# Attention layer with rotary embedding, followed by a routed mixture of experts

A Trainium2 kernel in raw Bass, and a series of changes to it. Each change is traced through the code, then its result is given.

The kernel runs 16 batches of 256 tokens through normalization, projection, rotary embedding, attention, a shared expert and top-4 routing, and then runs blocks of 128 routed tokens through their experts. `plan` sorts all stage steps into one `order`, and each of the five engine programs walks that list, issuing its own part of every step. Most products are formed from float32r high and low parts in three passes, and many results leave PSUM through ScalarE (high part) and VectorE (low part). Buffers are fixed SBUF tensors reused modulo small counts, and DRAM scratch holds the stacked queries and keys, the routed rows and three accumulators. Only the counting semaphores order one engine or DMA against another, with most waits written as a number derived from the batch or block index.

## The inputs

The reference program's inputs, by name, type and shape:

~~~text
L0_attn_x: float32 [16, 256, 256]
L0_attn_Wqkv: float32 [256, 768]
L0_attn_Wo: float32 [256, 256]
L0_ffn_Wg: float32 [16, 256]
L0_ffn_W1: float32 [16, 176, 256]
L0_ffn_W3: float32 [16, 176, 256]
L0_ffn_W2: float32 [16, 256, 176]
L0_ffn_Ws1: float32 [352, 256]
L0_ffn_Ws3: float32 [352, 256]
L0_ffn_Ws2: float32 [256, 352]
~~~

## The kernel

This version passes the check below. Parts that the changes do not touch are left out, as marked.

~~~python
from contextlib import ExitStack
import concourse.bass as bass
from concourse import mybir
F32 = mybir.dt.float32
F32R = mybir.dt.float32r
BF16 = mybir.dt.bfloat16
I32 = mybir.dt.int32
U32 = mybir.dt.uint32
ALU = mybir.AluOpType
ACT = mybir.ActivationFunctionType
AX = mybir.AxisListType
P = 128
B, S, D = 16, 256, 256
H, HD = 16, 16
PAIRS = HD // 2
TPB = S // P
KT = D // P
T = B * S
NT = T // P
E, TOPK = 16, 4
G, TOPG = 4, 2
I = 176
IC = 88
NC_E = I // IC
SI = 352
NC_S = SI // IC
EPS = 1e-5
VW = 32
HALVES = (slice(0, H // 2), slice(H // 2, H))
SLOT = HD
SLOTS = 3
KB = SLOTS * SLOT
HI_SLOTS, LO_SLOT = ((0, 1), (0, 2)), (2, 1)
ODD, MAXROW = 64, 112
UNITS, PASS = 6, 3
TOKEN = D + E
ROW = D + E + 4
NACC = 3
WE = KT * SI + NC_E * D
NEG = -1e30
CAP = T + P
NBLK = T * TOPK // P + E - 1
NX, NV, NPT, NXN = 5, 3, 2, 4
LOADS = 4
NXB, NYB, NST, NW = 6, 6, 4, 10
NF, TF = 8, 4
PASSES = ((0, 0), (0, 1), (1, 0))
class Waits:
    def __init__(self, eng):
        self.eng, self.reached = eng, {}
    def wait_ge(self, sem, value):
        if value > self.reached.get(id(sem), 0):
            self.eng.wait_ge(sem, value)
            self.reached[id(sem)] = value
STAGES = {
    "attend": ((2.13, 2.82), 19, 20),
    "maxima": ((1.2, 2.08), 19, 19),
    "project": ((0, 0.673), 18, 23),
    "mix": ((2.85, 3.9), 22, 23),
    "shared": ((4.092, 4.97), 16, 17),
    "route": ((5.023, 6.4), 39, 39),
    "load": ((-1, -0.99), 1, 1),
}
TAKES = {
    "project": {7: ["xT"], 10: ["q0"], 12: ["q1"], 15: ["v"]},
    "maxima": {**{k: [f"m{k}"] for k in range(UNITS)}, 7: ["mT0"],
               **{9 + k: [f"m{UNITS + k}"] for k in range(UNITS)}, 16: ["mT1"]},
    "mix": {0: ["o0"], 1: ["o1"], 6: ["oT"], 10: ["wo"], 20: ["x2T"]},
    "shared": {0: ["u00"], 3: ["u10", "h00"], 5: ["u01"], 6: ["h10"], 8: ["u11", "h01"], 11: ["h11", "y0"],
# ... lines 70 to 72 left out
GIVES = {
# ... lines 74 to 78 left out
               13: ["h11"], 15: ["y1"]},
    "route": {21: ["rank"]},
}
def plan():
    runs = [[b + start, (end - start) / steps, stage, b, n]
            for b in range(B) for stage, ((start, end), steps, n) in STAGES.items() if stage != "load" or b >= 2]
    runs += [[0, 0.3 / 10, "load_wqkv", 0, 7], [0.1, 3.4 / 19, "setup", 0, 19],
             [B - 1 + 2.799, 3.12 / 60, "experts", 0, 1000]]
    live = [[start, i, step, stage, b, n, 0] for i, (start, step, stage, b, n) in enumerate(runs)]
    idle, order, bank, last, done = [0, 1, 2, 3, 4], [], {}, [None] * 5, set()
    while live:
        run = min(live)
        _, _, step, stage, b, n, k = run
        run[0] += step
        gives, takes = GIVES.get(stage, {}).get(k, []), TAKES.get(stage, {}).get(k, [])
        if len(idle) + len(gives) < len(takes):
            continue
        if stage == "experts":
            more = "attend" if k < EXPERT_STEPS[0] else "mix" if k < EXPERT_STEPS[1] else "shared"
            if (more, B - 1) not in done:
                continue
        if stage == "setup" and k == 1 and ("load_wqkv", 0) not in done:
            continue
        order.append((stage, b, k))
        for name in gives:
            idle.append(bank[stage, b, name][0])
        for name in takes:
            i = idle.pop(0)
            bank[stage, b, name] = (i, last[i])
            last[i] = (stage, b, name)
        run[6] += 1
        if run[6] == (n if stage != "experts" else EXPERT_STEPS[2]):
            done.add((stage, b))
            live.remove(run)
    return order, bank, last
ON_ATTEND, ON_MIX = 9, 12
EXPERT_STEPS = (5 * ON_ATTEND, 5 * ON_MIX, 5 * ON_MIX + 1)
def layer_kernel(nc, a, out):
    ctx = ExitStack()
    with ctx:
        part1 = ExitStack()
        def sb(name, shape, dt, scope=None):
            return (scope or ctx).enter_context(nc.sbuf_tensor(name, shape, dt))
        def sb1(name, shape, dt):
            return sb(name, shape, dt, part1)
        def sem(name):
            return ctx.enter_context(nc.semaphore(name))
        def sems(name, n):
            return [sem(f"{name}{i}") for i in range(n)]
        qk_scr = nc.dram_tensor("qk_scr", (B, 2, SLOTS, 2, P, S), F32).ap()
        rows_scr = nc.dram_tensor("rows_scr", (E * CAP, ROW), F32).ap()
        acc_scr = [nc.dram_tensor(f"acc_scr{i}", (T + P, D), F32).ap() for i in range(NACC)]
        bank = [ctx.enter_context(nc.psum_tensor(f"bank{i}", [P, 512], F32)) for i in range(8)]
        SCORES, OUT = (5, 6), 7
# ... lines 133 to 154 left out
        off_t = sb("off_t", [P, NBLK], I32)
        def pair(name, shape, scope=part1):
            return [sb(f"{name}_{p}", shape, F32R, scope) for p in ("hi", "lo")]
        wqkv = pair("wqkv", [P, KT, 3 * D])
# ... lines 159 to 214 left out
        part2 = ExitStack()
        def sb2(name, shape, dt):
            return sb(name, shape, dt, part2)
        st = [sb2(f"st{i}", [P, WE], F32) for i in range(NST)]
        wexp = sb2("wexp", [P, E * 2 * WE], F32R)
        xb = [sb2(f"xb{i}", [P, ROW], F32) for i in range(NXB)]
        xbT = [pair(f"xbT{i}", [P, KT, P], part2) for i in range(2)]
        silu = sb2("silu", [P, I], F32)
        up = [sb2(f"up{i}", [P, I], F32) for i in range(2)]
        upT = [pair(f"upT{i}", [IC, NC_E, P], part2) for i in range(2)]
        yb = [sb2(f"yb{i}", [P, D], F32) for i in range(NYB)]
        picked = sb2("picked", [P, E], F32)
        weight = [sb2(f"weight{i}", [P, 1], F32) for i in range(NW)]
        token = [sb2(f"token{i}", [P, 1], I32) for i in range(NW)]
        part2.close()
        part3 = ExitStack()
# ... lines 231 to 238 left out
        d_base = sems("d_base", 2)
        d_rows = sems("d_rows", NXN)
        d_xb = sems("d_xb", NXB)
        d_add = sems("d_add", NACC)
        d_acc = sems("d_acc", NF)
        d_out = sems("d_out", NF)
        s_const, s_identb = sem("s_const"), sem("s_identb")
        s_stats, s_aggr, s_veps, s_rstd, s_shift, s_norm = (
            sems(f"s_{x}", 2) for x in ("stats", "aggr", "veps", "rstd", "shift", "norm"))
        (s_xn_turned, s_xT_hi, s_xT, s_qk, s_v, s_rope_ab, s_rope_sub, s_rope_add, s_vhat, s_qk_hi,
         s_qk_lo) = (sem(f"s_{x}") for x in ("xn_turned", "xT_hi", "xT", "qk", "v", "rope_ab", "rope_sub",
                                             "rope_add", "vhat", "qk_hi", "qk_lo"))
        s_raw, s_max, s_max_turned, s_nmax_hi, s_nmax = (
# ... lines 252 to 266 left out
             "xb_turned", "tok", "picked", "xbT_hi", "xbT", "weight", "hidden", "silu", "up", "up_turned", "upT_hi",
             "upT", "y", "yb", "part", "sum"))
        ROUTE = 22
        PICKED, PLACED = 18, 20
        TAB_OFF, TAB_ROW, TAB_PICKS = 11, 14, 15
        FILLED = 17 + NXN + 2 * NV
        CONSTS = FILLED + 4
        order, at_bank, last_in = plan()
        def given_back(stage, b, name):
            if stage == "project":
                return {"xT": (s_xT, b + 1), "q0": (s_rope_ab, 2 * b + 1), "q1": (s_rope_ab, 2 * b + 2),
                        "v": (s_vhat, b + 1)}[name]
            if stage == "maxima":
                half = int(name[2:]) if name[1] == "T" else 0
                return (s_nmax, 2 * b + half + 1) if name[1] == "T" else (s_max, 2 * UNITS * b + int(name[1:]) + 1)
            if stage == "mix":
                return {"o0": (s_o, 2 * b + 1), "o1": (s_o, 2 * b + 2), "oT": (s_oTn, b + 1), "wo": (s_x1, b + 1),
                        "x2T": (s_x2T, b + 1)}[name]
            if stage == "shared":
                i = int(name[1])
                if name[0] == "y":
                    return s_base[i], b + 1
                return (s_hid if name[0] == "u" else s_hidT)[i], 2 * b + int(name[2]) + 1
            return s_route, ROUTE * b + PLACED
        def of_bank(stage, b, name):
            return bank[at_bank[stage, b, name][0]]
# ... lines 293 to 297 left out
        def exact_sum(e, dst, src):
            with nc.allow_low_precision(reason="sums of whole numbers that the type holds exactly"):
                return e.tensor_reduce(dst, src, AX.X, ALU.add)
        def bc(ap, shape):
            return ap.to_broadcast(shape)
        def weight_views(name, dst, rows):
            k, n = dst[0].shape[1], dst[0].shape[2]
            return (wstage[0:rows, 0:k * n].rearrange("p (k n) -> p k n", k=k),
                    a[name].rearrange("(k p) n -> p k n", p=rows))
        WEIGHTS = (("wqkv", wqkv, P), ("wo", wo, P), ("wsg", wsg, P), ("ws2", ws2, IC))
# ... lines 308 to 310 left out
        def pair_of(head):
            return 4 * (head // 8) + head % 4
        def score_unit(n):
            return (0, 2 * n, 2) if n < 2 else (1, 0, 4)
        def sync_program(e):
            w = Waits(e)
            def load_x(b):
                if b >= NX:
                    w.wait_ge(s_x1, b - NX + 1)
                e.dma_start(x_in[b % NX][:], a["x"][b].rearrange("(i p) d -> p i d", p=P)).then_inc(d_x[b % NX], 16)
            def zero_sums():
                w.wait_ge(s_const, 2)
                for i in range(NACC):
                    first = T if i == 0 else 0
                    rows = acc_scr[i][first:T + P].rearrange("(n p) d -> p n d", p=P)
                    n = (T + P - first) // P
                    e.dma_start(rows, zero[:, 0:D].rearrange("p (o d) -> p o d", o=1).to_broadcast([P, n, D])
                                ).then_inc(d_zero, 16)
            def load_weights(i):
                w.wait_ge(s_w, i)
                dst, src = weight_views(*WEIGHTS[i])
                e.dma_start(dst, src).then_inc(d_stage, 16)
            def project(b, k):
                if k in (14, 18):
                    send(b, (k - 14) // 4)
                elif k in (19, 22):
                    stack(b, (k - 19) // 3)
# ... lines 338 to 341 left out
                    e.dma_start(qk_scr[b, qk, slot].rearrange("r w t -> w r t"), ropeds[0][:, qk, :, :].bitcast(F32)
                                ).then_inc(d_scr[qk], 16)
                w.wait_ge(s_qk_lo, 2 * b + qk + 1)
                e.dma_start(qk_scr[b, qk, LO_SLOT[qk]].rearrange("r w t -> w r t"),
                            ropeds[1][:, qk, :, :].bitcast(F32)).then_inc(d_scr[qk], 16)
            def stack(b, half):
                w.wait_ge(s_const, FILLED + 2 * (b % 2) + 2)
                w.wait_ge(s_scores, 4 * PASS * (b - 2) + 2 * PASS * (half + 1))
                for qk in range(2):
                    w.wait_ge(d_scr[qk], 48 * (b + 1))
                    rows = qk_scr[b, qk].rearrange("s r (p h) t -> (s r p) h t", h=H)
                    for quad in range(2):
                        first = 8 * half + 4 * quad
                        to = (first, 4 * half)[qk]
                        e.dma_start((qst, kst)[qk][b % 2][ODD * quad:ODD * quad + KB, to:to + 4, :].bitcast(F32),
                                    rows[:, first:first + 4, :]).then_inc(d_stack[b % 2][half], 16)
            def maxima(b, k):
                if k not in (9, 18):
# ... lines 360 to 365 left out
            def shared(b, k):
                if k != 16:
                    return
                w.wait_ge(s_base[0], b + 1)
                w.wait_ge(s_base[1], b + 1)
                e.dma_start(acc_scr[0][b * S:(b + 1) * S].rearrange("(i p) d -> p i d", p=P), base[b % 2][:]
                            ).then_inc(d_base[b % 2], 16)
            def load_expert(x):
                w.wait_ge(s_wexp, x - NST + 1)
                e.dma_start(st[x % NST][:], a["wexp"][x]).then_inc(d_w[x % NST], 16)
            def load_experts(k):
                if k == 0:
# ... lines 378 to 392 left out
                if k % 5 == 0:
                    if x in (ON_ATTEND,):
                        load_expert(x)
                    if x + 1 < last:
                        load_expert(x + 1)
            load_x(0)
            load_x(1)
            e.dma_start(cos_t[:], a["rope_cos"]).then_inc(d_const, 16)
            e.dma_start(sin_t[:], a["rope_sin"]).then_inc(d_const, 16)
            for stage, b, k in order:
                if stage == "project":
                    project(b, k)
                elif stage == "maxima":
                    maxima(b, k)
                elif stage == "shared":
                    shared(b, k)
                elif stage == "load":
                    load_x(b)
                    if b == 3:
                        zero_sums()
                elif stage == "load_wqkv" and k == 0:
                    load_weights(0)
                elif stage == "setup" and k in (1, 7, 13):
                    load_weights(1 + (k - 1) // 6)
                elif stage == "experts":
                    load_experts(k)
            w.wait_ge(s_tab, 1)
            for x, reg in enumerate(load_registers(e, "tail", tail[0:1, 0:E])):
                at = e.snap(reg, min_val=0, max_val=E * CAP - P)
                e.dma_start(rows_scr[bass.ds(at, P), :], zero[:]).then_inc(d_tail, 16)
            for x in range(min(ON_MIX + NST, E), E):
                load_expert(x)
# ... lines 425 to 435 left out
            for i in range(NACC):
                w.wait_ge(d_add[i], 16 * ((NBLK - i + NACC - 1) // NACC))
            for done in (s_y, s_yb, s_upT, s_weight):
                w.wait_ge(done, NBLK)
# ... lines 440 to 450 left out
        def tensor_program(e):
            w = Waits(e)
            def product(region, stationary, moving, contraction):
                n = 3 * contraction
                for j in range(n):
                    k, (s, m) = j // 3, PASSES[j % 3]
                    ins = e.matmul(region, stationary(s, k), moving(m, k), start=(j == 0), stop=(j == n - 1),
                                   skip_group_check=True)
                return ins
# ... lines 460 to 465 left out
            def project(b, k):
                if k == 7:
                    w.wait_ge(s_norm[0], 2 * b + 2)
                    w.wait_ge(s_const, 6)
                    turn(free_bank(w, "project", b, "xT"), xn).then_inc(s_xn_turned)
                elif k in (10, 12):
                    qk = (k - 10) // 2
                    ps = free_bank(w, "project", b, f"q{qk}")
                    w.wait_ge(s_xT, b + 1)
                    w.wait_ge(s_w, 1)
                    for two in range(2):
                        col = (2 * qk + two) * P
                        ins = product(ps[:, two * S:(two + 1) * S], lambda s, k: wqkv[s][:, k, col:col + P],
                                      lambda m, k: xT[m][:, k, :], KT)
                    ins.then_inc(s_qk)
                elif k == 15:
                    ps = free_bank(w, "project", b, "v")
                    for i in range(TPB):
                        ins = product(ps[:, i * D:(i + 1) * D], lambda s, k: xT[s][:, k, i * P:(i + 1) * P],
                                      lambda m, k: wqkv[m][:, k, 2 * D:3 * D], KT)
                    ins.then_inc(s_v)
            def raw_scores(b, j):
                half, h, n, i = maxima_unit(j)
# ... lines 489 to 584 left out
            def shared(b, k):
                if k in (3, 8):
                    gate_up(b, 1, (k - 3) // 5)
                elif k in (6, 11):
                    turn_hid(b, 1, (k - 6) // 5)
                elif k == 14:
                    down(b, 1)
                if k in (0, 5):
                    gate_up(b, 0, k // 5)
                elif k in (3, 8):
                    turn_hid(b, 0, (k - 3) // 5)
                elif k == 11:
                    down(b, 0)
            def route(b, k):
                if k != 20:
                    return
                ps = free_bank(w, "route", b, "rank")
                w.wait_ge(s_route, ROUTE * b + PICKED)
                w.wait_ge(s_chosen, b)
                w.wait_ge(s_const, 15)
                for dst, left, right, start, stop in (
                        (0, before_b[:], picks[:, 0, :], True, False), (0, ones_b[:], chosen[:], False, True),
                        (1, before_b[:], picks[:, 1, :], False, False), (1, ones_b[:], picks[:, 0, :], False, False),
                        (1, ones_b[:], chosen[:], False, True)):
                    ins = e.matmul(ps[:, dst * E:(dst + 1) * E], left, right, start=start, stop=stop,
                                   skip_group_check=True)
                ins.then_inc(s_ranked)
            for stage, b, k in order:
                if stage == "project":
# ... lines 614 to 640 left out
            def fetch_weights(j):
                w.wait_ge(s_tab, TAB_OFF)
                for i, reg in enumerate(load_registers(e, "offset", off_t[0:1, j:min(j + LOADS, NBLK)])):
                    at[j + i] = e.snap(reg, min_val=0, max_val=(E - 1) * 2 * WE)
            def weights(j, m, first, n, rows):
                return wexp[0:rows, bass.ds(at[j] + m * WE + first, n)]
            def turn_rows(j):
# ... lines 648 to 652 left out
                for k in range(KT):
                    ins = e.transpose(ps[:, k * P:(k + 1) * P], xb[j % NXB][:, k * P:(k + 1) * P], ident[:])
                ins.then_inc(s_xb_turned)
            def hidden(j):
                ps = bank[(2, 3)[j % 2]]
                w.wait_ge(s_xbT, j + 1)
                w.wait_ge(s_wexp, E)
                w.wait_ge(s_up, j - 1)
                product(ps[:, 0:SI], lambda s, k: xbT[j % 2][s][:, k, :], lambda m, k: weights(j, m, k * SI, SI, P), KT
                        ).then_inc(s_hidden)
                if j + 1 < NBLK and (j + 1) % LOADS == 0:
                    fetch_weights(j + 1)
            def turn_hidden(j):
                ps = bank[(4, 5)[j % 2]]
                w.wait_ge(s_up, j + 1)
                w.wait_ge(s_upT, j - 1)
                w.wait_ge(s_exp, 4 * PASS * B)
                for c in range(NC_E):
                    ins = e.transpose(ps[0:IC, c * P:(c + 1) * P], up[j % 2][:, c * IC:(c + 1) * IC], ident[:])
                ins.then_inc(s_up_turned)
            def result(j):
                ps = bank[(6, 7)[j % 2]]
                w.wait_ge(s_upT, j + 1)
                w.wait_ge(s_yb, j - 1)
                w.wait_ge(s_oT, 4 * B)
                product(ps[:, 0:D], lambda s, k: upT[j % 2][s][:, k, :],
                        lambda m, k: weights(j, m, KT * SI + k * D, D, IC), NC_E).then_inc(s_y)
            fetch_weights(0)
            for s in range(NBLK + 3):
                if s < NBLK:
                    turn_rows(s)
                if 0 <= s - 1 < NBLK:
                    hidden(s - 1)
# ... lines 686 to 689 left out
        def scalar_program(e):
# ... lines 691 to 697 left out
            def project(b, k):
                if k == 6:
                    w.wait_ge(s_shift[0], b + 1)
                    w.wait_ge(s_xn_turned, b)
                    w.wait_ge(d_x[b % NX], 16 * (b // NX + 1))
                    norm(b, 0, x_in[b % NX], xn)
                elif k == 8:
                    w.wait_ge(s_xn_turned, b + 1)
                    w.wait_ge(s_v, b)
                    e.activation(xT[0][:], view4(of_bank("project", b, "xT")), ACT.Copy).then_inc(s_xT_hi)
                elif k == 17:
                    w.wait_ge(s_v, b + 1)
                    w.wait_ge(s_const, FILLED)
                    w.wait_ge(s_pv, 4 * (b - NV) + 4)
                    ps = of_bank("project", b, "v")
                    e.activation(vhat[b % NV][:, :, :, 0:HD],
                                 ps[:, 0:TPB * D].rearrange("p (i h d) -> p i h d", i=TPB, h=H), ACT.Copy
                                 ).then_inc(s_vhat)
                elif k in (13, 16):
                    qk = (k - 13) // 3
                    w.wait_ge(s_rope_sub, 2 * b + qk + 1)
                    w.wait_ge(s_rope_add, 2 * b + qk + 1)
                    w.wait_ge(d_scr[qk], 48 * b)
                    e.activation(ropeds[0][:, qk, :, :], roped[:, qk, :, :], ACT.Copy).then_inc(s_qk_hi)
            def maxima(b, k):
                if k not in (8, 17):
# ... lines 724 to 730 left out
            def copy_out(b, g):
                w.wait_ge(s_pv, 4 * b + g + 1)
                w.wait_ge(s_o_turned, 2 * (b - 2) + 2)
                e.activation(oT[b % 2][:, g, :], bank[OUT][:, 0:S], ACT.Copy).then_inc(s_oT)
            def attend(b, k):
                g, r = divmod(k, 4)
# ... lines 737 to 754 left out
            def mix(b, k):
                if k == 7:
                    w.wait_ge(s_oTn_turned, b + 1)
                    w.wait_ge(s_wo, b)
                    e.activation(oTn[0][:], view4(of_bank("mix", b, "oT")), ACT.Copy).then_inc(s_oTn_hi)
                elif k == 19:
                    w.wait_ge(s_shift[1], b + 1)
# ... lines 762 to 765 left out
                elif k == 21:
                    w.wait_ge(s_x2_turned, b + 1)
                    w.wait_ge(s_gate_up[0], 2 * (b - 2) + 2)
                    w.wait_ge(s_gate_up[1], 2 * (b - 2) + 2)
                    e.activation(x2T[b % 2][0][:], view4(of_bank("mix", b, "x2T")), ACT.Copy).then_inc(s_x2T_hi)
            def gate(b, i, f):
                ps = of_bank("shared", b, f"u{i}{f}")
# ... lines 773 to 775 left out
                if f == 0:
                    w.wait_ge(s_route, ROUTE * (b - 2) + 5)
                    e.activation(lg[b % 2][:, i, :], ps[:, 2 * I:2 * I + E], ACT.Copy).then_inc(s_lg[i])
            def hid_hi(b, i, f):
                ps = of_bank("shared", b, f"h{i}{f}")
# ... lines 781 to 783 left out
                e.activation(hidT[i][0][:, 2 * f:2 * f + 2, :],
                             ps[0:IC, 0:2 * P].rearrange("p (c t) -> p c t", c=2), ACT.Copy).then_inc(s_hidT_hi[i])
            def shared(b, k):
                if k in (4, 9):
                    gate(b, 1, (k - 4) // 5)
                elif k in (7, 12):
                    hid_hi(b, 1, (k - 7) // 5)
                if k in (1, 6):
                    gate(b, 0, (k - 1) // 5)
                elif k in (4, 9):
                    hid_hi(b, 0, (k - 4) // 5)
            def route(b, k):
                if k == 2:
                    w.wait_ge(s_route, ROUTE * b + 2)
                    e.activation(lg[b % 2][:], lg[b % 2][:], ACT.Exp).then_inc(s_lexp)
            def weights_hi(i):
                dst, view = WEIGHTS[i][1], weight_views(*WEIGHTS[i])[0]
                w.wait_ge(d_stage, 16 * (i + 1))
                e.activation(dst[0][:], view, ACT.Copy).then_inc(s_w_hi)
            def expert_hi(x):
                w.wait_ge(d_w[x % NST], 16 * (x // NST + 1))
                e.activation(wexp[:, 2 * x * WE:(2 * x + 1) * WE], st[x % NST][:], ACT.Copy).then_inc(s_wexp_hi)
            for stage, b, k in order:
                if stage == "project":
                    project(b, k)
                elif stage == "maxima":
                    maxima(b, k)
                elif stage == "attend":
                    attend(b, k)
                elif stage == "mix":
                    mix(b, k)
                elif stage == "shared":
                    shared(b, k)
                elif stage == "route":
                    route(b, k)
                elif stage == "load_wqkv" and k == 4:
                    weights_hi(0)
                elif stage == "setup" and k in (5, 11, 17):
                    weights_hi(1 + (k - 5) // 6)
                elif stage == "experts" and k < EXPERT_STEPS[1] and k % 5 == 3:
                    if k > EXPERT_STEPS[0]:
                        w.wait_ge(s_x2T, B)
# ... lines 826 to 841 left out
            def turned_hi(j):
                w.wait_ge(s_xb_turned, j + 1)
                w.wait_ge(s_hidden, j - 1)
                e.activation(xbT[j % 2][0][:], bank[(0, 1)[j % 2]][:, 0:KT * P].rearrange("p (k t) -> p k t", k=KT),
                             ACT.Copy).then_inc(s_xbT_hi)
            def hidden(j):
                w.wait_ge(s_hidden, j + 1)
                w.wait_ge(s_up, j)
                e.activation(silu[:], bank[(2, 3)[j % 2]][:, 0:I], ACT.Silu).then_inc(s_silu)
            def hidden_hi(j):
                w.wait_ge(s_up_turned, j + 1)
                w.wait_ge(s_y, j - 1)
                e.activation(upT[j % 2][0][:],
                             bank[(4, 5)[j % 2]][0:IC, 0:NC_E * P].rearrange("p (c t) -> p c t", c=NC_E), ACT.Copy
                             ).then_inc(s_upT_hi)
            def result(j):
                w.wait_ge(s_y, j + 1)
                w.wait_ge(s_weight, j + 1)
                if j >= NYB:
                    w.wait_ge(d_add[(j - NYB) % NACC], 16 * ((j - NYB) // NACC + 1))
                e.activation(yb[j % NYB][:], bank[(6, 7)[j % 2]][:, 0:D], ACT.Copy, scale=weight[j % NW][:]
                             ).then_inc(s_yb)
# ... lines 864 to 878 left out
        def vector_program(e):
            w = Waits(e)
            def lo_of(pair_, src):
                return e.tensor_tensor(pair_[1], src, pair_[0].bitcast(F32), ALU.subtract)
            def view4(ps):
                return ps[:, 0:KT * S].rearrange("p (k s) -> p k s", k=KT)
            def moments(b, which, src, k):
# ... lines 886 to 895 left out
                elif k == 5:
                    w.wait_ge(s_rstd[which], b + 1)
                    e.scalar_tensor_tensor(out=shift[which][:], in0=mv[which][:, :, 0], scalar=-1.0,
                                           in1=rstd[which][:], op0=ALU.mult, op1=ALU.mult).then_inc(s_shift[which])
            def project(b, k):
                if k == 0:
                    w.wait_ge(d_x[b % NX], 16 * (b // NX + 1))
                if k == 5:
                    w.wait_ge(s_xn_turned, b)
                if k < 6:
                    moments(b, 0, x_in[b % NX], k)
                elif k == 9:
                    w.wait_ge(s_xT_hi, b + 1)
                    lo_of([u[:] for u in xT], view4(of_bank("project", b, "xT"))).then_inc(s_xT)
                elif k in (11, 14):
                    qk = (k - 11) // 3
                    both = of_bank("project", b, f"q{qk}")[:, 0:2 * S].rearrange("p (r s) -> p r s", r=2)
                    w.wait_ge(s_qk, 2 * b + qk + 1)
                    w.wait_ge(d_const, 32)
                    w.wait_ge(s_rope_sub, 2 * b + qk)
                    w.wait_ge(s_rope_add, 2 * b + qk)
                    for dst, table in ((rope_a, cos_t), (rope_b, sin_t)):
                        ins = e.tensor_tensor(dst[:], both, bc(table[:].rearrange("p (o s) -> p o s", o=1), [P, 2, S]),
                                              ALU.mult)
                    ins.then_inc(s_rope_ab)
                elif k in (15, 17):
                    qk = (k - 15) // 2
                    w.wait_ge(s_qk_hi, 2 * b + qk + 1)
                    w.wait_ge(d_scr[qk], 48 * b)
                    lo_of([u[:, qk, :, :] for u in ropeds], roped[:, qk, :, :]).then_inc(s_qk_lo)
            def maximum(b, j):
                half, h, n, i = maxima_unit(j)
# ... lines 928 to 993 left out
            def shared(b, k):
                if k in (5, 10):
                    gated(b, 1, (k - 5) // 5)
                elif k in (8, 13):
                    hid_lo(b, 1, (k - 8) // 5)
                elif k == 15:
                    add_base(b, 1)
                if k in (2, 7):
                    gated(b, 0, (k - 2) // 5)
                elif k in (5, 10):
                    hid_lo(b, 0, (k - 5) // 5)
                elif k == 12:
                    add_base(b, 0)
            def route(b, k):
# ... lines 1008 to 1053 left out
                elif k == 12:
                    w.wait_ge(s_route, at + 11)
                    e.tensor_tensor(mview, by_group, bc(gsel[:].rearrange("p i (g o) -> p i g o", o=1),
                                                        [P, TPB, G, E // G]), ALU.mult).then_inc(s_route)
                elif k == 13:
                    w.wait_ge(s_route, at + 12)
# ... lines 1060 to 1083 left out
                elif k == 19:
                    w.wait_ge(s_route, at + 18)
                    w.wait_ge(s_token, b + 1)
                    e.tensor_tensor(x2[:, :, D:D + E], score[:], picks[:], ALU.mult).then_inc(s_route)
                elif k == 21:
                    w.wait_ge(s_ranked, b + 1)
# ... lines 1090 to 1093 left out
                elif k == 22:
                    w.wait_ge(s_route, at + 20)
                    e.tensor_tensor(placed[:], onehot[:], bc(place[:].rearrange("p i (k e) -> p i k e", k=1), full2),
                                    ALU.mult).then_inc(s_route)
                elif k == 23:
                    w.wait_ge(s_route, at + 21)
# ... lines 1100 to 1102 left out
            def weights_lo(i):
                dst, view = WEIGHTS[i][1], weight_views(*WEIGHTS[i])[0]
                w.wait_ge(s_w_hi, i + 1)
                lo_of([u[:] for u in dst], view).then_inc(s_w)
            def expert_lo(x):
                w.wait_ge(s_wexp_hi, x + 1)
                lo_of([wexp[:, (2 * x + m) * WE:(2 * x + m + 1) * WE] for m in range(2)], st[x % NST][:]
                      ).then_inc(s_wexp)
            w.wait_ge(s_const, 6)
            e.tensor_copy(ident_b[:], ident[:]).then_inc(s_identb)
            for stage, b, k in order:
                if stage == "project":
                    project(b, k)
                elif stage == "maxima":
                    maxima(b, k)
                elif stage == "mix":
                    mix(b, k)
                elif stage == "shared":
                    shared(b, k)
                elif stage == "route":
                    route(b, k)
                elif stage == "load_wqkv" and k == 5:
                    weights_lo(0)
                elif stage == "setup" and k in (6, 12, 18):
                    weights_lo(1 + (k - 6) // 6)
                elif stage == "experts" and k < EXPERT_STEPS[1] and k % 5 == 4:
                    expert_lo(k // 5)
            cb, eb = bank[0], bank[1]
            w.wait_ge(s_tab_pe, 1)
            e.tensor_tensor(tail[:], cb[0:1, 0:E], region[0:1, :], ALU.add).then_inc(s_tab)
            e.tensor_scalar(nblk_i[:], cb[0:E, P:2 * P], P / 2 - 0.5, 1.0 / P, ALU.add, ALU.mult).then_inc(s_tab)
            w.wait_ge(s_tab, 2)
            e.tensor_copy(nblk[:], nblk_i[:]).then_inc(s_tab)
# ... lines 1136 to 1138 left out
            w.wait_ge(s_tab, 5)
            e.tensor_scalar(wrap[:], blk[:], total[:], total[:], ALU.is_ge, ALU.mult).then_inc(s_tab)
            e.tensor_scalar(beyond[:], blk[:], total[:], None, ALU.is_ge).then_inc(s_tab)
            w.wait_ge(s_tab, 7)
# ... lines 1143 to 1147 left out
            w.wait_ge(s_tab, 10)
            e.tensor_scalar(off_t[:], expert[:], float(2 * WE), None, ALU.mult).then_inc(s_tab)
            e.tensor_tensor(row_f[:], blk[:], eb[:, NBLK:2 * NBLK], ALU.subtract).then_inc(s_tab)
            w.wait_ge(s_tab, 12)
            e.tensor_scalar(row_f[:], row_f[:], float(P), None, ALU.mult).then_inc(s_tab)
            w.wait_ge(s_tab, 13)
            e.scalar_tensor_tensor(out=row_t[:], in0=expert[:], scalar=float(CAP), in1=row_f[:], op0=ALU.mult,
# ... lines 1155 to 1161 left out
            def gathered(j):
                x = xb[j % NXB]
                w.wait_ge(d_xb[j % NXB], 16 * (j // NXB + 1))
                if j >= NW:
                    w.wait_ge(d_add[(j - NW) % NACC], 16 * ((j - NW) // NACC + 1))
                e.tensor_copy(token[j % NW][:], x[:, TOKEN:TOKEN + 1].bitcast(I32)).then_inc(s_tok)
                w.wait_ge(s_tab, TAB_PICKS)
                w.wait_ge(s_weight, j)
                e.scalar_tensor_tensor(out=picked[:], in0=iota_e[:], scalar=picks_of[:, j:j + 1], in1=x[:, D:D + E],
                                       op0=ALU.is_equal, op1=ALU.mult).then_inc(s_picked)
                w.wait_ge(s_xbT_hi, j + 1)
                lo_of([u[:] for u in xbT[j % 2]],
                      bank[(0, 1)[j % 2]][:, 0:KT * P].rearrange("p (k t) -> p k t", k=KT)).then_inc(s_xbT)
                w.wait_ge(s_picked, j + 1)
                w.wait_ge(s_yb, j - NW + 1)
                e.tensor_reduce(weight[j % NW][:], picked[:], AX.X, ALU.add).then_inc(s_weight)
            def hidden(j):
                w.wait_ge(s_silu, j + 1)
                w.wait_ge(s_up_turned, j - 1)
                e.tensor_tensor(up[j % 2][:], silu[:], bank[(2, 3)[j % 2]][:, I:SI], ALU.mult).then_inc(s_up)
            def hidden_lo(j):
                w.wait_ge(s_upT_hi, j + 1)
                lo_of([u[:] for u in upT[j % 2]],
                      bank[(4, 5)[j % 2]][0:IC, 0:NC_E * P].rearrange("p (c t) -> p c t", c=NC_E)).then_inc(s_upT)
            def sum_of(f):
                w.wait_ge(s_part, f + 1)
                e.tensor_tensor(acc[f][0][:], acc[f][0][:], acc[f][1][:], ALU.add).then_inc(s_sum)
            for s in range(NBLK + 2):
                if s < NBLK:
                    gathered(s)
# ... lines 1192 to 1195 left out
            for f in range(NF):
                w.wait_ge(d_acc[f], 16 * NACC)
                e.tensor_tensor(acc[f][1][:], acc[f][1][:], acc[f][2][:], ALU.add).then_inc(s_part)
                if f:
                    sum_of(f - 1)
            sum_of(NF - 1)
        def gpsimd_program(e):
            w = Waits(e)
            exact = dict(allow_small_or_imprecise_dtypes=True)
            e.memset(zero[:], 0.0).then_inc(s_const)
            w.wait_ge(s_const, 1)
            e.iota(zero[:, TOKEN:TOKEN + 1].bitcast(I32), pattern=[[1, 1]], base=T, channel_multiplier=1
                   ).then_inc(s_const)
            e.iota(blk[:], pattern=[[1, NBLK]], base=0, channel_multiplier=0, **exact).then_inc(s_const)
            e.memset(ident[:], 0.0).then_inc(s_const)
            e.memset(half_pow[:], -0.5).then_inc(s_const)
            w.wait_ge(s_const, 5)
# ... lines 1213 to 1234 left out
            def project(b, k):
                if k == 3:
                    rstd_of(b, 0)
                elif k in (12, 15):
                    qk = (k - 12) // 3
                    w.wait_ge(s_rope_ab, 2 * b + qk + 1)
                    w.wait_ge(s_qk_lo, 2 * (b - 1) + qk + 1)
                    e.tensor_tensor(roped[:, qk, 0, :], rope_a[:, 0, :], rope_b[:, 1, :], ALU.subtract
                                    ).then_inc(s_rope_sub)
                    e.tensor_tensor(roped[:, qk, 1, :], rope_a[:, 1, :], rope_b[:, 0, :], ALU.add).then_inc(s_rope_add)
# ... lines 1245 to 1251 left out
            def route(b, k):
                x2 = xn2[b % NXN]
                if k == 2:
                    w.wait_ge(s_norm[1], 2 * b + 2)
                    w.wait_ge(d_rows[b % NXN], 128 * (b // NXN))
                    w.wait_ge(s_const, 17 + NXN)
                    e.iota(x2[:, :, TOKEN:TOKEN + 1].bitcast(I32), pattern=[[P, TPB], [1, 1]], base=b * S,
                           channel_multiplier=1).then_inc(s_token)
                elif k == 21:
                    w.wait_ge(s_ranked, b + 1)
                    e.tensor_tensor(chosen[:], chosen[:], picks[:, 0, :], ALU.add).then_inc(s_chosen0)
                    w.wait_ge(s_chosen0, b + 1)
                    e.tensor_tensor(chosen[:], chosen[:], picks[:, 1, :], ALU.add).then_inc(s_chosen)
                elif k >= 24 and k % 2 == 0 and k < 24 + 2 * TPB * TOPK:
                    i, r = divmod((k - 24) // 2, TOPK)
                    w.wait_ge(s_route, ROUTE * b + ROUTE)
                    w.wait_ge(s_token, b + 1)
                    e.indirect_dma_start(
                        rows_scr[:, :], bass.IndirectOffsetOnAxis(ap=rows_of[b % 2][:, i, r:r + 1].bitcast(U32),
                                                                  axis=0), x2[:, i, :], None
                    ).then_inc(d_rows[b % NXN], 16)
            for stage, b, k in order:
# ... lines 1274 to 1281 left out
                elif stage == "setup" and k == 1:
                    for v in vhat:
                        e.memset(v[:], 0.0).then_inc(s_const)
                    w.wait_ge(s_const, 17 + NXN + NV)
                    for v in vhat:
                        e.memset(v[:, :, :, HD:HD + 1], 1.0).then_inc(s_const)
                elif stage == "setup" and k in (2, 4):
                    i = k // 2 - 1
                    e.memset(kst[i][:].bitcast(F32), 1.0).then_inc(s_const)
                    e.memset(qst[i][:].bitcast(F32), 0.0).then_inc(s_const)
            w.wait_ge(d_zero, 16 * NACC)
            for i in range(2):
                w.wait_ge(d_base[i], 16 * (B // 2))
            for j in range(NBLK):
                w.wait_ge(s_tok, j + 1)
                w.wait_ge(s_yb, j + 1)
                if j >= NACC:
                    w.wait_ge(d_add[j % NACC], 16 * (j // NACC))
                e.indirect_dma_start(
                    acc_scr[j % NACC][:, :], bass.IndirectOffsetOnAxis(ap=token[j % NW][:].bitcast(U32), axis=0),
                    yb[j % NYB][:], None, compute_op=ALU.add).then_inc(d_add[j % NACC], 16)
        with nc.Block() as block:
            @block.sync
# ... lines 1305 to 1318 left out
def kernel(L0_attn_x, L0_attn_Wqkv, L0_attn_Wo, L0_ffn_Wg, L0_ffn_W1, L0_ffn_W3, L0_ffn_W2, L0_ffn_Ws1, L0_ffn_Ws3,
# ... lines 1320 to 1327 left out
    order = np.concatenate([cols, D + cols, np.arange(2 * D, 3 * D)])
    s1, s3 = np.asarray(L0_ffn_Ws1).T, np.asarray(L0_ffn_Ws3).T
    w1, w3, w2 = (np.asarray(v).transpose(0, 2, 1) for v in (L0_ffn_W1, L0_ffn_W3, L0_ffn_W2))
    wexp = np.zeros((E, P, WE), np.float32)
    wexp[:, :, :KT * SI] = (np.concatenate([w1, w3], axis=2).reshape(E, KT, P, SI).transpose(0, 2, 1, 3)
                            .reshape(E, P, KT * SI))
    wexp[:, :IC, KT * SI:] = w2.reshape(E, NC_E, IC, D).transpose(0, 2, 1, 3).reshape(E, IC, NC_E * D)
    arrays = {
        "x": np.ascontiguousarray(L0_attn_x),
        "wqkv": np.ascontiguousarray(w[:, order]),
        "wo": np.ascontiguousarray(L0_attn_Wo),
        "wsg": np.ascontiguousarray(np.concatenate([s1[:, :I], s3[:, :I], np.asarray(L0_ffn_Wg).T, s1[:, I:], s3[:, I:]],
                                                   axis=1)),
# ... lines 1341 to 1346 left out
    aps = {n: nc.dram_tensor(f"in_{n}", v.shape, mybir.dt.from_np(v.dtype), kind="ExternalInput").ap()
           for n, v in arrays.items()}
    out = nc.dram_tensor("out_0", (B, S, D), F32, kind="ExternalOutput").ap()
# ... lines 1350 to 1353 left out
~~~

## The check

Each version is built for the chip and then run in the instruction-level simulator with its race detector on. The run must end, and the outputs must be finite and agree with the reference within bounds. A version can fail by a data race (a PSUM bank conflict among them), a semaphore race, a deadlock, NaN or inf, wrong values, a read of memory that it has not written, or a refusal by the build. The simulator fills memory that was never written with NaN and refuses most reads of bytes that still belong to an earlier tile.

## Change 1, to the kernel above

~~~diff
--- before.py
+++ after.py
@@ -40,6 +40,8 @@
 NEG = -1e30
 CAP = T + P
 NBLK = T * TOPK // P + E - 1
+ZEROS = [(0, T, 1)] + [(i, n * P, TPB * 3) for i in range(1, NACC) for n in range(0, T // P - TPB, TPB * 3)]
+ZEROS += [(i, T - TPB * P, TPB + 1) for i in range(1, NACC)]
 NX, NV, NPT, NXN = 5, 3, 2, 4
 LOADS = 4
 NXB, NYB, NST, NW = 6, 6, 4, 10
@@ -60,6 +62,7 @@
     "shared": ((4.092, 4.97), 16, 17),
     "route": ((5.023, 6.4), 39, 39),
     "load": ((-1, -0.99), 1, 1),
+    "clear": ((0.38, 0.39), 1, 1),
 }
 TAKES = {
     "project": {7: ["xT"], 10: ["q0"], 12: ["q1"], 15: ["v"]},
@@ -82,7 +85,7 @@
 def plan():
     runs = [[b + start, (end - start) / steps, stage, b, n]
             for b in range(B) for stage, ((start, end), steps, n) in STAGES.items() if stage != "load" or b >= 2]
-    runs += [[0, 0.3 / 10, "load_wqkv", 0, 7], [0.1, 3.4 / 19, "setup", 0, 19],
+    runs += [[0, 0.6 / 10, "load_wqkv", 0, 7], [0.1, 3.4 / 19, "setup", 0, 19],
              [B - 1 + 2.799, 3.12 / 60, "experts", 0, 1000]]
     live = [[start, i, step, stage, b, n, 0] for i, (start, step, stage, b, n) in enumerate(runs)]
     idle, order, bank, last, done = [0, 1, 2, 3, 4], [], {}, [None] * 5, set()
@@ -242,6 +245,7 @@
         d_add = sems("d_add", NACC)
         d_acc = sems("d_acc", NF)
         d_out = sems("d_out", NF)
+        s_stack = sems("s_stack", 2)
         s_const, s_identb = sem("s_const"), sem("s_identb")
         s_stats, s_aggr, s_veps, s_rstd, s_shift, s_norm = (
             sems(f"s_{x}", 2) for x in ("stats", "aggr", "veps", "rstd", "shift", "norm"))
@@ -270,7 +274,6 @@
         PICKED, PLACED = 18, 20
         TAB_OFF, TAB_ROW, TAB_PICKS = 11, 14, 15
         FILLED = 17 + NXN + 2 * NV
-        CONSTS = FILLED + 4
         order, at_bank, last_in = plan()
         def given_back(stage, b, name):
             if stage == "project":
@@ -318,14 +321,12 @@
                 if b >= NX:
                     w.wait_ge(s_x1, b - NX + 1)
                 e.dma_start(x_in[b % NX][:], a["x"][b].rearrange("(i p) d -> p i d", p=P)).then_inc(d_x[b % NX], 16)
-            def zero_sums():
+            def zero_sums(n):
+                i, first, tiles = ZEROS[n]
                 w.wait_ge(s_const, 2)
-                for i in range(NACC):
-                    first = T if i == 0 else 0
-                    rows = acc_scr[i][first:T + P].rearrange("(n p) d -> p n d", p=P)
-                    n = (T + P - first) // P
-                    e.dma_start(rows, zero[:, 0:D].rearrange("p (o d) -> p o d", o=1).to_broadcast([P, n, D])
-                                ).then_inc(d_zero, 16)
+                rows = acc_scr[i][first:first + tiles * P].rearrange("(n p) d -> p n d", p=P)
+                e.dma_start(rows, zero[:, 0:D].rearrange("p (o d) -> p o d", o=1).to_broadcast([P, tiles, D])
+                            ).then_inc(d_zero, 16)
             def load_weights(i):
                 w.wait_ge(s_w, i)
                 dst, src = weight_views(*WEIGHTS[i])
@@ -345,7 +346,7 @@
                 e.dma_start(qk_scr[b, qk, LO_SLOT[qk]].rearrange("r w t -> w r t"),
                             ropeds[1][:, qk, :, :].bitcast(F32)).then_inc(d_scr[qk], 16)
             def stack(b, half):
-                w.wait_ge(s_const, FILLED + 2 * (b % 2) + 2)
+                w.wait_ge(s_stack[b % 2], 2)
                 w.wait_ge(s_scores, 4 * PASS * (b - 2) + 2 * PASS * (half + 1))
                 for qk in range(2):
                     w.wait_ge(d_scr[qk], 48 * (b + 1))
@@ -396,9 +397,10 @@
                     if x + 1 < last:
                         load_expert(x + 1)
             load_x(0)
-            load_x(1)
+            load_weights(0)
             e.dma_start(cos_t[:], a["rope_cos"]).then_inc(d_const, 16)
             e.dma_start(sin_t[:], a["rope_sin"]).then_inc(d_const, 16)
+            load_x(1)
             for stage, b, k in order:
                 if stage == "project":
                     project(b, k)
@@ -408,10 +410,9 @@
                     shared(b, k)
                 elif stage == "load":
                     load_x(b)
-                    if b == 3:
-                        zero_sums()
-                elif stage == "load_wqkv" and k == 0:
-                    load_weights(0)
+                elif stage == "clear":
+                    if 3 <= b < 3 + len(ZEROS):
+                        zero_sums(b - 3)
                 elif stage == "setup" and k in (1, 7, 13):
                     load_weights(1 + (k - 1) // 6)
                 elif stage == "experts":
@@ -803,6 +804,11 @@
             def expert_hi(x):
                 w.wait_ge(d_w[x % NST], 16 * (x // NST + 1))
                 e.activation(wexp[:, 2 * x * WE:(2 * x + 1) * WE], st[x % NST][:], ACT.Copy).then_inc(s_wexp_hi)
+            def clear_queries(i):
+                e.activation(qst[i][:], bc(zero[:, 0:S].rearrange("p (o s) -> p o s", o=1), [P, H, S]), ACT.Copy
+                             ).then_inc(s_stack[i])
+            w.wait_ge(s_const, 1)
+            clear_queries(0)
             for stage, b, k in order:
                 if stage == "project":
                     project(b, k)
@@ -816,6 +822,8 @@
                     shared(b, k)
                 elif stage == "route":
                     route(b, k)
+                elif stage == "setup" and k == 2:
+                    clear_queries(1)
                 elif stage == "load_wqkv" and k == 4:
                     weights_hi(0)
                 elif stage == "setup" and k in (5, 11, 17):
@@ -1108,6 +1116,7 @@
                 w.wait_ge(s_wexp_hi, x + 1)
                 lo_of([wexp[:, (2 * x + m) * WE:(2 * x + m + 1) * WE] for m in range(2)], st[x % NST][:]
                       ).then_inc(s_wexp)
+            e.memset(kst[0][:].bitcast(F32), 1.0).then_inc(s_stack[0])
             w.wait_ge(s_const, 6)
             e.tensor_copy(ident_b[:], ident[:]).then_inc(s_identb)
             for stage, b, k in order:
~~~

The change moves the first fills of `qst` and `kst` towards ScalarE and VectorE under a new `s_stack`, splits `zero_sums` into the `ZEROS` pieces, and reorders the opening loads. Two things are to be checked: whether each `s_stack[i]` reaches the 2 that `stack` waits for, and whether every write to `qst`, `kst` and `acc_scr` is ordered before the DMAs that follow it.

`stack` now waits with `w.wait_ge(s_stack[b % 2], 2)`. `s_stack[0]` is raised by `clear_queries(0)` and by VectorE's memset of `kst[0]`, which makes 2. `s_stack[1]` is raised by `clear_queries(1)` alone and stops at 1, so SyncE would park in batch 1's `stack`. That is project step 19 of batch 1, behind the setup fills, so the fills are met first.

GpSimd keeps its branch `elif stage == "setup" and k in (2, 4)`. At step 4, `e.memset(qst[i][:].bitcast(F32), 0.0)` writes all of `qst[1]` and is increment 31 of `s_const`. ScalarE's `clear_queries(1)`, at setup step 2, writes the same bytes with no wait of its own. The highest printed `s_const` wait before it is `FILLED` = 17 + 4 + 6 = 27, in batch 0's project step 17, which the `vhat` fills satisfy.

GpSimd's branch waits for nothing from ScalarE. The Trainium skill (Trainium Architecture — The Big Picture) says that engines synchronize only through semaphores, so the two writes of `qst[1]` race. At the tail, `16 * NACC` = 48 also covers only 3 of 13 `acc_scr` pieces.

Verdict: it fails with a data race.

Result: the version failed with a data race.

~~~text
RaceCondition: Single-core race (core 0)
WRITE(qst1) without proper synchronization with prior op WRITE(qst1) which is Pool instruction #41, but this WRITE is only synchronized with Pool instructions through #37.
Prior Instruction I-11170 :  PL Memset out=[dt.float32@qst1_set:[[4096, 128], [1, 4096]]] mode=Const constant=0  update:S[s_const]++1
Current Instruction I-3102 : ACT Activation out=[dt.float32r@qst1_set:[[4096, 128], [1, 4096]]] in=[dt.float32@zero_set:[[276, 128], [0, 16], [1, 256]], 0, 1, 0] func=ActivationFunctionType.Copy  update:S[s_stack1]++1
~~~

## Change 2, to the kernel above

~~~diff
--- before.py
+++ after.py
@@ -21,7 +21,7 @@
 G, TOPG = 4, 2
 I = 176
 IC = 88
-NC_E = I // IC
+IA, IB = 112, 64
 SI = 352
 NC_S = SI // IC
 EPS = 1e-5
@@ -36,7 +36,7 @@
 TOKEN = D + E
 ROW = D + E + 4
 NACC = 3
-WE = KT * SI + NC_E * D
+WE = KT * SI + 2 * D
 NEG = -1e30
 CAP = T + P
 NBLK = T * TOPK // P + E - 1
@@ -220,8 +220,9 @@
         xb = [sb2(f"xb{i}", [P, ROW], F32) for i in range(NXB)]
         xbT = [pair(f"xbT{i}", [P, KT, P], part2) for i in range(2)]
         silu = sb2("silu", [P, I], F32)
-        up = [sb2(f"up{i}", [P, I], F32) for i in range(2)]
-        upT = [pair(f"upT{i}", [IC, NC_E, P], part2) for i in range(2)]
+        up = [sb2(f"up{i}", [P, I + IB], F32) for i in range(2)]
+        upT = [sb2(f"upT{i}", [P, 2, P], F32R) for i in range(2)]
+        upT_lo = [sb2(f"upT_lo{i}", [IA, P], F32R) for i in range(2)]
         yb = [sb2(f"yb{i}", [P, D], F32) for i in range(NYB)]
         picked = sb2("picked", [P, E], F32)
         weight = [sb2(f"weight{i}", [P, 1], F32) for i in range(NW)]
@@ -667,16 +668,22 @@
                 w.wait_ge(s_up, j + 1)
                 w.wait_ge(s_upT, j - 1)
                 w.wait_ge(s_exp, 4 * PASS * B)
-                for c in range(NC_E):
-                    ins = e.transpose(ps[0:IC, c * P:(c + 1) * P], up[j % 2][:, c * IC:(c + 1) * IC], ident[:])
-                ins.then_inc(s_up_turned)
+                e.transpose(ps[:, 0:P], up[j % 2][:, 0:P], ident[:])
+                e.transpose(ps[:, P:2 * P], up[j % 2][:, IA:IA + 2 * IB], ident[:]).then_inc(s_up_turned)
             def result(j):
                 ps = bank[(6, 7)[j % 2]]
                 w.wait_ge(s_upT, j + 1)
                 w.wait_ge(s_yb, j - 1)
                 w.wait_ge(s_oT, 4 * B)
-                product(ps[:, 0:D], lambda s, k: upT[j % 2][s][:, k, :],
-                        lambda m, k: weights(j, m, KT * SI + k * D, D, IC), NC_E).then_inc(s_y)
+                hi, lo = upT[j % 2], upT_lo[j % 2]
+                first = [weights(j, m, KT * SI, D, IA) for m in range(2)]
+                rest = [weights(j, m, KT * SI + D, D, P) for m in range(2)]
+                parts = ((hi[0:IA, 0, :], first[0]), (hi[0:IA, 0, :], first[1]), (lo[:], first[0]),
+                         (hi[:, 1, :], rest[0]), (hi[:, 1, :], rest[1]))
+                for n, (left, right) in enumerate(parts):
+                    ins = e.matmul(ps[:, 0:D], left, right, start=n == 0, stop=n == len(parts) - 1,
+                                   skip_group_check=True)
+                ins.then_inc(s_y)
             fetch_weights(0)
             for s in range(NBLK + 3):
                 if s < NBLK:
@@ -851,9 +858,8 @@
             def hidden_hi(j):
                 w.wait_ge(s_up_turned, j + 1)
                 w.wait_ge(s_y, j - 1)
-                e.activation(upT[j % 2][0][:],
-                             bank[(4, 5)[j % 2]][0:IC, 0:NC_E * P].rearrange("p (c t) -> p c t", c=NC_E), ACT.Copy
-                             ).then_inc(s_upT_hi)
+                e.activation(upT[j % 2][:], bank[(4, 5)[j % 2]][:, 0:2 * P].rearrange("p (c t) -> p c t", c=2),
+                             ACT.Copy).then_inc(s_upT_hi)
             def result(j):
                 w.wait_ge(s_y, j + 1)
                 w.wait_ge(s_weight, j + 1)
@@ -1178,11 +1184,14 @@
             def hidden(j):
                 w.wait_ge(s_silu, j + 1)
                 w.wait_ge(s_up_turned, j - 1)
-                e.tensor_tensor(up[j % 2][:], silu[:], bank[(2, 3)[j % 2]][:, I:SI], ALU.mult).then_inc(s_up)
+                ps = bank[(2, 3)[j % 2]]
+                e.tensor_tensor(up[j % 2][:, 0:I], silu[:], ps[:, I:SI], ALU.mult)
+                e.tensor_tensor(up[j % 2][:, I:I + IB], silu[:, IA:I], ps[:, I + IA:SI], ALU.mult).then_inc(s_up)
             def hidden_lo(j):
                 w.wait_ge(s_upT_hi, j + 1)
-                lo_of([u[:] for u in upT[j % 2]],
-                      bank[(4, 5)[j % 2]][0:IC, 0:NC_E * P].rearrange("p (c t) -> p c t", c=NC_E)).then_inc(s_upT)
+                ps, hi = bank[(4, 5)[j % 2]], upT[j % 2]
+                lo_of((hi[0:IA, 0, :], upT_lo[j % 2][:]), ps[0:IA, 0:P])
+                lo_of((hi[IB:P, 1, :], hi[IB:P, 1, :]), ps[IB:P, P:2 * P]).then_inc(s_upT)
             def sum_of(f):
                 w.wait_ge(s_part, f + 1)
                 e.tensor_tensor(acc[f][0][:], acc[f][0][:], acc[f][1][:], ALU.add).then_inc(s_sum)
@@ -1331,7 +1340,8 @@
     wexp = np.zeros((E, P, WE), np.float32)
     wexp[:, :, :KT * SI] = (np.concatenate([w1, w3], axis=2).reshape(E, KT, P, SI).transpose(0, 2, 1, 3)
                             .reshape(E, P, KT * SI))
-    wexp[:, :IC, KT * SI:] = w2.reshape(E, NC_E, IC, D).transpose(0, 2, 1, 3).reshape(E, IC, NC_E * D)
+    wexp[:, :IA, KT * SI:KT * SI + D] = w2[:, :IA]
+    wexp[:, :IB, KT * SI + D:] = wexp[:, IB:, KT * SI + D:] = w2[:, IA:]
     arrays = {
         "x": np.ascontiguousarray(L0_attn_x),
         "wqkv": np.ascontiguousarray(w[:, order]),
~~~

The change splits the expert hidden width into 112 and 64 columns, stacks high and low parts of the 64 on partitions, and uses five matmuls in `result`. Two things are to be checked: whether the halves of `upT[:, 1, :]` pair with the repeated `w2` rows in `wexp`, and whether the in-place `lo_of` on `hi[IB:P, 1, :]` falls between `s_upT_hi` and the matmuls' reads.

VectorE's `hidden` writes `up` columns 0–175, then columns 176–239 from `silu[:, IA:I]` and `ps[:, I + IA:SI]`, 64 columns each, so these repeat 112–175. The transpose of `up[j % 2][:, IA:IA + 2 * IB]` puts those 64 columns on partitions 0–63 and again on 64–127. The host writes `w2[:, IA:]` to rows `:IB` and `IB:`, so partitions p and p + 64 of `hi[:, 1, :]` meet the same `w2` row. Columns 0–111 meet `w2[:, :IA]`, and 112 + 64 = 176 covers the width once.

ScalarE writes all of `upT[j % 2]` after `w.wait_ge(s_y, j - 1)`, when `result(j - 2)` has read it, and raises `s_upT_hi`. `hidden_lo` waits for that count, and its second `lo_of` replaces each element on partitions 64–127 by its own remainder.

Only that second `lo_of` raises `s_upT`. It reads PSUM from partition 64, after a read from partition 0. The Trainium skill (VectorE: DVE Perf Modes) holds such an instruction until earlier ones finish. `result` and the next `turn_hidden` on that bank wait on `s_upT`, so both subtractions precede the matmuls and the bank's reuse.

Verdict: it passes the check.

Result: the version passed the check.

## Change 3, to the kernel above

~~~diff
--- before.py
+++ after.py
@@ -60,6 +60,7 @@
     "shared": ((4.092, 4.97), 16, 17),
     "route": ((5.023, 6.4), 39, 39),
     "load": ((-1, -0.99), 1, 1),
+    "clear": ((0.38, 0.39), 1, 1),
 }
 TAKES = {
     "project": {7: ["xT"], 10: ["q0"], 12: ["q1"], 15: ["v"]},
@@ -82,7 +83,7 @@
 def plan():
     runs = [[b + start, (end - start) / steps, stage, b, n]
             for b in range(B) for stage, ((start, end), steps, n) in STAGES.items() if stage != "load" or b >= 2]
-    runs += [[0, 0.3 / 10, "load_wqkv", 0, 7], [0.1, 3.4 / 19, "setup", 0, 19],
+    runs += [[0, 0.6 / 10, "load_wqkv", 0, 7], [0.1, 3.4 / 19, "setup", 0, 19],
              [B - 1 + 2.799, 3.12 / 60, "experts", 0, 1000]]
     live = [[start, i, step, stage, b, n, 0] for i, (start, step, stage, b, n) in enumerate(runs)]
     idle, order, bank, last, done = [0, 1, 2, 3, 4], [], {}, [None] * 5, set()
~~~

The change adds a "clear" stage to `STAGES` and doubles the step of the `load_wqkv` run in `plan`. Two things are to be checked: whether the new `order` still places `weights_hi(0)`, `weights_lo(0)` and the setup fills so that the `s_w` and `s_const` waits can be met, and whether every engine's dispatch passes over "clear" without an instruction or a bank.

With a step of 0.06, `weights_hi(0)` and `weights_lo(0)` stand at 0.24 and 0.30, ahead of TensorE's first `w.wait_ge(s_w, 1)` at project step 10, 0.374. `weights_hi(0)` needs only `d_stage` 16, from the load at step 0. The run ends at 0.36, so setup step 1, due at 0.279, meets the `("load_wqkv", 0) not in done` guard and returns at 0.458, and later setup steps move by the same 0.179.

The `vhat` fills at 0.458 bring `s_const` to 27, ahead of ScalarE's `FILLED` wait at 0.636. The `kst` and `qst` fills at 0.637 and 0.995 bring it to 29 and 31, ahead of `stack` at 0.71 and 1.71. `load_weights(1)` at 0.458 follows `weights_lo(0)`, and `weights_lo(1)` at 1.35 still precedes batch 0's mix at 2.85, as `weights_lo(2)` and `weights_lo(3)` at 2.43 and 3.50 precede its shared expert at 4.09. All engines walk this one `order`, and no wait is edited.

Each "clear" run has one step. The diff adds no "clear" key to `TAKES` or `GIVES`, so both lookups return `[]` and `idle` keeps its banks. SyncE and VectorE compare `stage` with fixed names in chains that have no `else`, the printed branches of the other engines also name a stage, and the diff adds no branch, so no printed branch issues anything for "clear".

Verdict: it passes the check.

Result: the version passed the check.
